# A change to a kernel

A Trainium2 kernel in Tile for eight cores. Each change is traced through the code before it is run; then its result is given, and at the end why.

## The inputs

From the reference program:

~~~python
kernel_name = 'mk_audio_tower_d1_tok_audfeat512_r4_ef332b'
~~~

The reference program's inputs, by name, type and shape, before any split over the cores:

~~~text
x: bfloat16 [8, 375, 23]
L0_tok_W: bfloat16 [128, 115]
L0_tok_b: bfloat16 [128]
L0_attn_ln_g: bfloat16 [128]
L0_attn_ln_b: bfloat16 [128]
L0_attn_w_qkv: bfloat16 [128, 1536]
L0_attn_w_out: bfloat16 [512, 128]
L0_attn_b_out: bfloat16 [128]
L0_attn_w_res: bfloat16 [8, 1, 33, 1]
L0_ffn_positions: bfloat16 [128, 128]
L0_ffn_scales: bfloat16 [128]
L0_ffn_value_weight: bfloat16 [128, 128, 128]
L0_ffn_out_W: bfloat16 [128, 128]
L0_ffn_out_b: bfloat16 [128]
~~~

## The kernel

This version passes the check below.

~~~python
import ml_dtypes
import numpy as np
import concourse.bass as bass
from concourse import mybir
from concourse.kernels.custom_comms.operand import get_peer_info
from concourse.libnrt import ArmIdentity
F = mybir.dt.float32
B = mybir.dt.bfloat16
H = mybir.dt.float16
ACT = mybir.ActivationFunctionType
ALU = mybir.AluOpType
AX = mybir.AxisListType
PAD = 13
N = 384
NTOK = 2968.0
EPS = 1e-5
HALVES = (slice(0, 64), slice(64, 128))
def input_shard_spec():
    return {"x": (("core_a", "core_b", "hbm"), None, None)}
def kernel(tc, ins, outs):
    nc = tc.nc
    out = outs[0]
    GROUP = [list(range(8))]
    PA = {ArmIdentity(k, n=128).logical: ArmIdentity(k, n=128).pa for k in range(128)}
    v, s, g, pe, sp = nc.vector, nc.scalar, nc.gpsimd, nc.tensor, nc.sync
    cn = np.zeros((128, 258), np.float32)
    for t in range(3):
        for p in range(128):
            pos_ = t * 128 + p
            if pos_ >= PAD:
                cn[p, t * 64 + pos_ // 6] = 1
    cn[:, 192:256] = np.array([sum(1 for k in range(6 * m, 6 * m + 6) if k >= PAD) / 6 for m in range(64)])
    cn[0:64, 256] = 1
    cn[64:128, 257] = 1
    cdram = nc.inline_tensor(cn.astype(ml_dtypes.bfloat16), name="ctab")
    sn = np.zeros((32, 3), np.float32)
    for r in range(8):
        for k in range(2):
            sn[r * 4 + k, 0] = 1 / NTOK
            sn[r * 4 + k, 1] = -1 / NTOK
            sn[r * 4 + 2 + k, 2] = 1 / NTOK
    sdram = nc.inline_tensor(sn, name="stab")
    def mm(o, l, r, start=True, stop=True, **k):
        return pe.matmul(o, l, r, start=start, stop=stop, **k)
    def quad(o, l, r, pairs, start=True, stop=True):
        for j, p in enumerate(pairs):
            for sl in HALVES:
                mm(o[sl, j, :], l(sl, p), r(sl, p), start=start, stop=stop, skip_group_check=True)
    ENG = mybir.EngineType
    with (
        nc.allow_low_precision(reason="fp32 inside, rounded once on output"),
        tc.manual_schedule(engines={ENG.SP, ENG.PE, ENG.DVE, ENG.Activation, ENG.Pool}),
        tc.sbuf_pool(name="cst", bufs=1) as cp,
        tc.sbuf_pool(name="wk", bufs=3) as wp,
        tc.sbuf_pool(name="pk", bufs=4) as kp,
        tc.sbuf_pool(name="yk", bufs=6) as yp,
        tc.psum_pool(name="psa", bufs=3) as pa,
        tc.psum_pool(name="psb", bufs=3) as pb,
        tc.psum_pool(name="psc", bufs=1) as pc,
        tc.tile_pool(name="dr", bufs=1, space=bass.MemoryType.DRAM) as dp,
    ):
        cnt = [0]
        jk = [None]
        def T(shape, dt, name):
            return cp.tile(shape, dt, name=name)
        def ps(name, shape=(128, 512), dt=F, tag="w"):
            cnt[0] += 1
            if tag == "j":
                jk[0] = None
            pool = {"w": pa, "y": pb, "z": pc, "j": pc}[tag]
            return pool.tile(list(shape), dt, name=f"{name}_{cnt[0]}", tag=tag)
        s.preload_act_table_set("natural_log_exp_and_others")
        xw = T([128, 3, 115], B, "xw")
        xin = ins["x"]
        sp.dma_start(out=xw[PAD:128, 0, :], in_=bass.AP(xin, 0, [[23, 115], [1, 115]]))
        sp.dma_start(out=xw[:, 1:3, :], in_=bass.AP(xin, 115 * 23, [[23, 128], [128 * 23, 2], [1, 115]]))
        tokW = T([128, 115], B, "tokW")
        s.dma_start(out=tokW[:], in_=ins["L0_tok_W"][:])
        cols = T([128, 3], B, "cols")
        s.dma_start(out=cols[:, 0:1], in_=ins["L0_tok_b"][:].unsqueeze(1))
        wqkv = T([128, 1536], B, "wqkv")
        sp.dma_start(out=wqkv[:], in_=ins["L0_attn_w_qkv"][:])
        pos = T([128, 128], B, "pos")
        sp.dma_start(out=pos[:], in_=ins["L0_ffn_positions"][:])
        oW = T([128, 128], B, "oW")
        sp.dma_start(out=oW[:], in_=ins["L0_ffn_out_W"][:])
        sel2 = T([32, 3], F, "sel2")
        sp.dma_start(out=sel2[:], in_=sdram[:])
        ct = T([128, 258], B, "ct")
        sp.dma_start(out=ct[:], in_=cdram[:])
        colg = T([128, 2], B, "colg")
        sp.dma_start(out=colg[:, 0:1], in_=ins["L0_attn_ln_g"][:].unsqueeze(1))
        sp.dma_start(out=colg[:, 1:2], in_=ins["L0_attn_ln_b"][:].unsqueeze(1))
        wres = T([8, 33], B, "wres")
        sp.dma_start(out=wres[:], in_=ins["L0_attn_w_res"][:].rearrange("h a k b -> h (a k b)"))
        wsrc = T([128, 512], B, "wsrc")
        v.memset(wsrc[:], 0.0)
        onesb = T([128, 128], B, "onesb")
        g.memset(onesb[:], 1.0)
        ident = T([128, 128], B, "ident")
        g.affine_select(ident[:], onesb[:], [[-1, 128]], ALU.is_equal, 0.0, base=0, channel_multiplier=1)
        v.memset(xw[0:PAD, 0, :], 0.0)
        zer = T([128, 1], F, "zer")
        v.memset(zer[:], 0.0)
        hr = T([128, N], F, "hr")
        v.memset(hr[:, 0:PAD], 0.0)
        xnT = T([128, N], B, "xnT")
        v.memset(xnT[:, 0:PAD], 0.0)
        idf = T([128, 128], F, "idf")
        v.tensor_copy(idf[:], ident[:])
        idh = T([128, 128], H, "idh")
        v.tensor_copy(idh[:], ident[:])
        eye = T([128, 64], H, "eye")
        for sl in HALVES:
            v.tensor_copy(eye[sl, :], ident[sl, sl])
        i275 = T([128, 64], H, "i275")
        v.tensor_scalar(i275[:], eye[:], 2.75, None, ALU.mult)
        i3p = T([128, 64], H, "i3p")
        v.tensor_scalar(i3p[:], eye[:], 3.375, None, ALU.mult)
        i3n = T([128, 64], H, "i3n")
        v.tensor_scalar(i3n[:], eye[:], -3.375, None, ALU.mult)
        onesf = T([2, 128], F, "onesf")
        g.memset(onesf[:], 1.0)
        epsc = T([128, 4], F, "epsc")
        g.memset(epsc[:, 0:1], EPS)
        g.memset(epsc[:, 1:2], EPS * EPS)
        g.memset(epsc[:, 2:3], 0.1)
        g.memset(epsc[:, 3:4], 1e-12)
        mone = T([128, 1], F, "mone")
        g.memset(mone[:], -1.0)
        wz = T([8, 287], B, "wz")
        g.memset(wz[:], 0.0)
        V = T([128, 8, 16, 128], B, "V")
        gat = T([128, 2, 8, 128], B, "gat")
        gat2 = T([64, 8, 256], B, "gat2")
        blk = T([8, 8, 64], B, "blk")
        g.affine_select(
            blk[:], onesb[0:8, 0:64].unsqueeze(1).to_broadcast([8, 8, 64]), [[-1, 8], [0, 64]], ALU.is_equal, 0.0,
            base=0, channel_multiplier=1,
        )
        sel = T([128, 24, 16, 8], B, "sel")
        selv = sel[:].rearrange("p a i j -> p a (i j)")
        idx = ident[:].rearrange("p (j d) -> p d j", d=16)
        idn = ident[:].rearrange("p (i g) -> p g i", g=8)
        cen = T([128, 128], B, "cen")
        g.tensor_scalar(cen[:], ident[:], -1.0 / 128, None, ALU.add)
        for i in range(13):
            g.tensor_copy(sel[:, 0:16, i, :], idx)
        def warm(n):
            for _ in range(n):
                if jk[0] is None:
                    jk[0] = ps("junk", tag="j")
                mm(jk[0][:, 0:128], wsrc[:, 0:128], wsrc[:, 0:128], skip_group_check=True)
        warm(28)
        HF = 192
        pT = ps("pT", (128, 512), B)
        pe.transpose(pT[0:115, 0:128], xw[:, 0, :], ident[:])
        pe.transpose(pT[0:115, 384:512], tokW[:], ident[:])
        for t in (1, 2):
            pe.transpose(pT[0:115, t * 128 : (t + 1) * 128], xw[:, t, :], ident[:])
        wxT = T([115, 512], B, "wxT")
        v.tensor_copy(wxT[:], pT[0:115, :])
        colf = T([128, 1], F, "colf")
        s.copy(colf[:], cols[:, 0:1])
        pha = ps("pha", (128, HF))
        phb = ps("phb", (128, HF))
        mm(phb[:], wxT[:, 384:512], wxT[:, HF:N])
        mm(pha[:], wxT[:, 384:512], wxT[:, 0:HF])
        junk = T([128, N], F, "junk")
        stat = T([128, 4], F, "stat")
        s.activation(hr[:, HF:N], phb[:], ACT.Relu, bias=colf[:], accum_out=stat[:, 0:1])
        s.activation(junk[:, HF:N], hr[:, HF:N], ACT.Square, accum_out=stat[:, 2:3])
        v.scalar_tensor_tensor(
            hr[:, PAD:HF], pha[:, PAD:HF], colf[:], zer[:].to_broadcast([128, HF - PAD]), ALU.add, ALU.max,
            accum_out=stat[:, 1:2],
        )
        v.scalar_tensor_tensor(
            junk[:, PAD:HF], hr[:, PAD:HF], 1.0, hr[:, PAD:HF], ALU.mult, ALU.mult, accum_out=stat[:, 3:4]
        )
        wT = T([128, 8, 128], B, "wT")
        pwT = []
        for q in range(2):
            pt_ = ps("pwT", (128, 512), B, tag="y")
            pwT.append(pt_)
            for p in range(4):
                pe.transpose(pt_[:, p * 128 : (p + 1) * 128], wqkv[:, (q * 4 + p) * 128 : (q * 4 + p + 1) * 128], ident[:])
        warm(8)
        pst = ps("pst", (4, 128))
        mm(pst[:], stat[:], idf[:])
        srow = T([4, 128], F, "srow")
        v.tensor_copy(srow[:], pst[:])
        arow = T([32, 128], F, "arow")
        with tc.collective(replica_groups=GROUP, shared_outs=[arow[:]], sems=1) as cc:
            inc = cc.remote_dma_broadcast_einops(arow[:], srow[:], remote_sem=cc.sems[0], repeat="R p f -> S (R p) f")
            cc.wait_inc(cc.sems[0], inc, acquire=[arow[:]])
        s.copy(wT[:, 4:8, :].rearrange("p a b -> p (a b)"), pwT[1][:])
        v.tensor_copy(wT[:, 0:4, :].rearrange("p a b -> p (a b)"), pwT[0][:])
        warm(14)
        psm = ps("psm", (128, 3))
        mm(psm[:], arow[:], sel2[:])
        mkq = T([128, 4, 2, 128], B, "mkq")
        mqk = T([128, 4, 2, 128], B, "mqk")
        pwm = []
        for a, b in ((4, 0), (0, 4)):
            for q, sl in enumerate(HALVES):
                pw = ps("pw", (128, 4, 128), tag="y") if len(pwm) < 3 else ps("pw", (128, 4, 128), tag="z")
                for p in range(4):
                    mm(pw[:, p, :], wT[sl, a + p, :], wT[sl, b + p, :])
                pwm.append(pw)
        bn = T([128, 5], F, "bn")
        v.tensor_copy(bn[:, 3:4], psm[:, 0:1])
        v.tensor_scalar(bn[:, 0:1], psm[:, 0:1], psm[:, 1:2], EPS, ALU.mult, ALU.add)
        s.activation(bn[:, 1:2], psm[:, 2:3], ACT.Ln, bias=bn[:, 0:1])
        s.activation(bn[:, 2:3], bn[:, 1:2], ACT.Exp, scale=-0.5)
        for dst, q, pw in ((mkq, 0, pwm[0]), (mkq, 1, pwm[1]), (mqk, 1, pwm[3])):
            s.copy(dst[:, :, q, :], pw[:])
        warm(16)
        hn = T([128, N], H, "hn")
        pht = [ps("pht", (128, 128), H) for t in range(3)]
        for t in range(3):
            v.tensor_scalar(
                hn[:, t * 128 : (t + 1) * 128], hr[:, t * 128 : (t + 1) * 128], bn[:, 3:4], bn[:, 2:3],
                ALU.subtract, ALU.mult,
            )
            pe.transpose(pht[t][:], hn[:, t * 128 : (t + 1) * 128], idh[:])
        wout = T([128, 4, 128], B, "wout")
        g.tensor_copy(wout[0:1, 0, 0:1], arow[0:1, 0:1])
        gf = T([128, 3], F, "gf")
        g.tensor_copy(gf[:, 0:2], colg[:])
        g.tensor_scalar(gf[:, 2:3], gf[:, 0:1], 1.0 / 6, None, ALU.mult)
        cntb = T([128, 64], F, "cntb")
        g.tensor_scalar(cntb[:], ct[:, 192:256], gf[:, 1:2], None, ALU.mult)
        sp.dma_start(out=wout[:], in_=ins["L0_attn_w_out"][:].rearrange("(a p) c -> p a c", p=128))
        wzd = dp.tile([8, 287], B, name="wzd")
        toep = T([128, 8, 160], B, "toep")
        g.tensor_copy(wz[:, 127:160], wres[:, ::-1])
        sp.dma_start(out=wzd[:], in_=wz[:])
        wzt = wzd[:]
        rows = T([128, 3, 128], B, "rows")
        sp.dma_start(out=rows[:, 0, :], in_=ins["L0_attn_b_out"][:].partition_broadcast(128))
        sp.dma_start(out=rows[:, 1, :], in_=ins["L0_ffn_scales"][:].partition_broadcast(128))
        sp.dma_start(out=rows[:, 2, :], in_=ins["L0_ffn_out_b"][:].partition_broadcast(128))
        sp.dma_start(out=toep[:], in_=bass.AP(wzt.tensor, wzt.offset, [[1, 128], [287, 8], [1, 160]]))
        for i in range(13, 16):
            g.tensor_copy(sel[:, 0:16, i, :], idx)
        for j in range(8):
            g.tensor_copy(sel[:, 16:24, :, j], idn)
        mv = T([128, 3, 2], F, "mv")
        st6 = T([128, 3, 6], F, "st6")
        lw = T([128, 12], F, "lw")
        xn = T([128, 3, 128], B, "xn")
        def lns(t):
            v.bn_stats(st6[:, t, :], pht[t][:])
        def lna(t):
            v.bn_aggr(mv[:, t, :], st6[:, t, :])
            s.activation(lw[:, t : t + 1], mv[:, t, 1:2], ACT.Ln, bias=epsc[:, 1:2], scale=1.0 + EPS)
            s.activation(lw[:, 3 + t : 4 + t], lw[:, t : t + 1], ACT.Exp, scale=-0.5)
        def lnx(t):
            v.tensor_scalar(xn[:, t, :], pht[t][:], mv[:, t, 0:1], lw[:, 3 + t : 4 + t], ALU.subtract, ALU.mult)
        lns(0), lna(0), lns(1), lna(1), lnx(0), lns(2), lna(2), lnx(1), lnx(2)
        s.copy(mqk[:, :, 0, :], pwm[2][:])
        posT = T([128, 128], B, "posT")
        pos0 = T([128, 128], B, "pos0")
        posq = T([128, 128], B, "posq")
        posb = T([128, 128], F, "posb")
        oWT = T([128, 128], B, "oWT")
        pf_ = ps("pT3", (128, 256), B, tag="y")
        pe.transpose(pf_[:, 0:128], pos[:], ident[:])
        pe.transpose(pf_[:, 128:256], oW[:], ident[:])
        warm(34)
        pxl = ps("pxl", (128, 64), tag="z")
        for t in range(3):
            mm(pxl[:], xn[:, t, :], ct[:, t * 64 : (t + 1) * 64], start=t == 0, stop=t == 2)
        xl = T([128, 64], B, "xl")
        v.scalar_tensor_tensor(xl[:], pxl[:], gf[:, 2:3], cntb[:], ALU.mult, ALU.add)
        hs = T([128, 3, 128], F, "hs")
        for t in range(3):
            s.copy(hs[:, t, :], pht[t][:])
        s.activation(lw[:, 6:9], mv[:, :, 1], ACT.Ln, bias=epsc[:, 0:1])
        s.activation(lw[:, 9:12], lw[:, 6:9], ACT.Exp, scale=-0.5)
        s.copy(pos0[:], pf_[:, 0:128])
        s.copy(oWT[:], pf_[:, 128:256])
        hx = T([128, 3, 128], F, "hx")
        def hx_t(t):
            g.tensor_scalar(hx[:, t, :], hs[:, t, :], mv[:, t, 0:1], lw[:, 9 + t : 10 + t], ALU.subtract, ALU.mult)
        hx_t(0)
        pxT = ps("pxT", (128, N), B)
        for t in range(3):
            pe.transpose(pxT[:, t * 128 : (t + 1) * 128], xn[:, t, :], ident[:])
        gm = T([128, 512], B, "gm")
        pg = [ps("pg", (128, 256), tag="y") for q in range(2)]
        for h in range(8):
            mm(pg[h // 4][:, (h % 4) * 64 : (h % 4) * 64 + 64], mkq[:, h // 2, h % 2, :], xl[:])
        v.tensor_scalar(gm[:, 0:256], pg[0][:], 0.125, None, ALU.mult)
        s.mul(gm[:, 256:512], pg[1][:], 0.125)
        hm = T([128, 512], B, "hm")
        phm = ps("phm")
        for h in range(8):
            mm(phm[:, h * 64 : (h + 1) * 64], mqk[:, h // 2, h % 2, :], xl[:])
        s.mul(hm[:], phm[:], 0.125)
        p2 = ps("p2", (128, 4, 64), tag="z")
        gv = gm[:].rearrange("p (a q m) -> p a q m", a=4, q=2)
        for q, sl in enumerate(HALVES):
            mm(p2[sl], xl[:], gv[:, :, q, :], skip_group_check=True)
        v.tensor_scalar(xnT[:, PAD:N], pxT[:, PAD:N], gf[:, 0:1], gf[:, 1:2], ALU.mult, ALU.add)
        xnR = T([128, N], B, "xnR")
        g.tensor_copy(xnR[:].rearrange("p (a b) -> p a b", a=3), xnT[:].rearrange("p (a b) -> p a b", a=3)[:, :, ::-1])
        sm = T([128, 16], F, "sm")
        v.tensor_reduce(sm[:, 0:4], p2[:], axis=AX.X, op=ALU.max, negate=True)
        e2 = T([128, 4, 64], H, "e2")
        for p in range(4):
            s.activation(e2[:, p, :], p2[:, p, :], ACT.Exp, bias=sm[:, p : p + 1], accum_out=sm[:, 4 + p : 5 + p])
        hx_t(1)
        hx_t(2)
        g.tensor_tensor(hx[:], hx[:], hs[:], op=ALU.add)
        vt = T([128, 3, 512], B, "vt")
        m3 = T([128, 8], F, "m3")
        e3r = T([128, 4, N], B, "e3r")
        e3 = T([128, 3, 512], B, "e3")
        r3 = T([128, 4], F, "r3")
        w3 = T([128, 4, 64], B, "w3")
        U = T([128, 4, 128], H, "U")
        m1 = T([128, 3, 8], B, "m1")
        m1T = T([8, 3, 128], B, "m1T")
        e1 = T([128, 3, 512], B, "e1")
        sq1 = T([128, 3, 8, 32], F, "sq1")
        a1 = T([128, 4, N], B, "a1")
        resT = T([128, 4, N], B, "resT")
        P_ = {}
        def tl(t):
            return slice(t * 128, (t + 1) * 128)
        def pv_mm(t):
            P_["v", t] = ps("pv", tag="j" if t == 1 else "w")
            mm(P_["v", t][:], xnR[:, tl(t)], wqkv[:, 1024:1536])
        def pv_ev(t):
            s.copy(vt[:, t, :], P_["v", t][:])
        def p3_mm(p):
            P_["3", p] = ps("p3", (128, N))
            mm(P_["3", p][:], hm[:, tl(p)], xnR[:])
        def p3_mx(p):
            v.tensor_reduce(m3[:, p : p + 1], P_["3", p][:], axis=AX.X, op=ALU.max, negate=True)
        def p3_ex(p):
            s.activation(
                e3r[:, p, :], P_["3", p][:], ACT.Exp, bias=m3[:, p : p + 1], accum_out=m3[:, 4 + p : 5 + p]
            )
        def e3_T(t):
            P_["e3", t] = ps("p3t", (128, 512), B)
            for p in range(4):
                pe.transpose(P_["e3", t][:, tl(p)], e3r[:, p, tl(t)], ident[:])
        def e3_ev(t, e):
            (s.copy if e else v.tensor_copy)(e3[:, t, :], P_["e3", t][:])
        def w3_mm(ps_):
            if "w3" not in P_:
                P_["w3"] = ps("pw3", (128, 4, 64))
            for p in ps_:
                for t in range(3):
                    for q, sl in enumerate(HALVES):
                        c0 = p * 128 + q * 64
                        mm(P_["w3"][sl, p, :], vt[:, t, c0 : c0 + 64], e3[:, t, c0 : c0 + 64], start=t == 0,
                           stop=t == 2, skip_group_check=True)
        def u_mm():
            P_["u"] = ps("pu0", (128, 4, 128))
            quad(P_["u"], lambda sl, p: w3[sl, p, :], lambda sl, p: wout[sl, p, :], range(4))
        def u_ev():
            v.tensor_tensor(U[:], P_["u"][:], r3[:].unsqueeze(2).to_broadcast([128, 4, 128]), op=ALU.mult)
        def p1_mm(t):
            P_["1", t] = ps("p1")
            mm(P_["1", t][:], xnT[:, tl(t)], gm[:], stop=False, skip_group_check=True)
        def p1_mx(t):
            v.tensor_reduce(
                m1[:, t, :], P_["1", t][:].rearrange("p (a b) -> p a b", a=8), axis=AX.X, op=ALU.max, negate=True
            )
        def p1_T(ts_):
            jk[0] = None
            P_["m"] = ps("pm", (8, 256), tag="j")
            for k, t in enumerate(ts_):
                mm(P_["m"][:, k * 128 : (k + 1) * 128], m1[:, t, :], ident[:])
        def p1_Te(ts_):
            v.tensor_copy(
                m1T[:, ts_[0] : ts_[-1] + 1, :].rearrange("p a b -> p (a b)"), P_["m"][:, 0 : len(ts_) * 128]
            )
        def p1_sub(t):
            mm(P_["1", t][:], m1T[:, t, :], blk[:].rearrange("p a b -> p (a b)"), start=False, skip_group_check=True)
        def e1_ex(t):
            s.activation(e1[:, t, :], P_["1", t][:], ACT.Exp)
            e1_sum(t)
        def e1_sum(t):
            src_ = e1[:, t, :].rearrange("p (a b) -> p a b", a=8)
            w_ = 32
            while w_:
                g.tensor_tensor(sq1[:, t, :, 0:w_], src_[:, :, 0:w_], src_[:, :, w_ : 2 * w_], op=ALU.add)
                src_ = sq1[:, t]
                w_ //= 2
        def e1_rec(t):
            e1v = e1[:, t, :].rearrange("p (a b) -> p a b", a=8)
            v.reciprocal(sq1[:, t, :, 1:2], sq1[:, t, :, 0:1])
            g.tensor_tensor(e1v, e1v, sq1[:, t, :, 1:2].to_broadcast([128, 8, 64]), op=ALU.mult)
        def a1_T(t):
            P_["a", t] = ps("pa1", (128, 4, 128), B)
            for p in range(4):
                pe.transpose(P_["a", t][:, p, :], e1[:, t, tl(p)], ident[:])
        def a1_ev(t):
            v.tensor_copy(a1[:, :, tl(t)], P_["a", t][:])
        def cv_mm(p):
            pr = P_["c", p] = ps("pr", (128, N), tag="j")
            for t in range(3):
                lo_c = max(0, t * 128 - 16)
                hi_c = min(N, t * 128 + 144)
                q0 = lo_c - (t * 128 - 16)
                for q, sl in enumerate(HALVES):
                    c0 = p * 128 + q * 64
                    mm(pr[sl, lo_c:hi_c], vt[:, t, c0 : c0 + 64], toep[:, 2 * p + q, q0 : q0 + hi_c - lo_c],
                       start=t == 0, stop=t == 2, skip_group_check=True)
        def cv_ev(p):
            s.copy(resT[:, p, :], P_["c", p][:])
        def ro_mm(t):
            n = 2 if t else 1
            P_["o", t] = ps("po", (128, n, 128))
            mm(P_["o", t][:], idf[:], hx[:, t : t + n, :], stop=False, skip_group_check=True)
            for k in range(n):
                for p in range(4):
                    mm(P_["o", t][:, k, :], resT[:, p, tl(t + k)], wout[:, p, :], start=False, stop=False,
                       skip_group_check=True)
        def po_mm(t):
            n = 2 if t else 1
            for k in range(n):
                for p in range(4):
                    mm(P_["o", t][:, k, :], a1[:, p, tl(t + k)], P[:, p, :], start=False, stop=p == 3,
                       skip_group_check=True)
        def fw_q():
            P_["q"] = ps("pq", (128, 256), tag="j")
            mm(P_["q"][:, 0:128], cen[:], pos0[:])
            mm(P_["q"][:, 128:256], onesb[:], posq[:])
        def fw_qe():
            s.mul(posT[:], P_["q"][:, 0:128], -2.0)
            s.copy(posb[:], P_["q"][:, 128:256])
            g.memset(gat[:], 0.0)
            g.memset(gat2[:], 0.0)
        bg = {
            "0A": lambda: (p3_mm(0), warm(4), p3_mx(0)),
            "0G": lambda: (p1_mm(2), warm(2)),
            "0B": lambda: (e1_ex(1), p3_ex(0), p1_mx(2)),
            "1A": lambda: (p3_mm(1), p1_T((2,)), p1_Te((2,)), p3_mx(1)),
            "1G": lambda: (p3_mm(2), p1_sub(2), warm(2)),
            "1B": lambda: (e1_ex(2), p3_ex(1), e1_rec(0), p3_mx(2)),
            "2A": lambda: (p3_mm(3), warm(2), s.activation(posq[:], pos0[:], ACT.Square)),
            "2G": lambda: (cv_mm(0),),
            "2B": lambda: (p3_ex(2), cv_ev(0), e1_rec(1), p3_mx(3)),
            "3A": lambda: (cv_mm(1),),
            "3G": lambda: (a1_T(0),),
            "3B": lambda: (p3_ex(3), cv_ev(1), a1_ev(0)),
            "4A": lambda: (cv_mm(2), a1_T(1), e1_rec(2), a1_ev(1)),
            "4G": lambda: (e3_T(0), e3_T(1)),
            "4B": lambda: (e3_ev(0, 1), cv_ev(2), e3_ev(1, 0)),
            "5A": lambda: (e3_T(2), cv_mm(3), e3_ev(2, 0)),
            "5G": lambda: (w3_mm(range(4)),),
            "5B": lambda: (s.copy(w3[:], P_["w3"][:]), cv_ev(3), v.reciprocal(r3[:], m3[:, 4:8])),
            "6A": lambda: (a1_T(2), u_mm(), a1_ev(2), u_ev()),
            "6G": lambda: (fw_q(), fw_qe(), ro_mm(0)),
        }
        p1_mm(0)
        p1_mm(1)
        p1_mx(0)
        p1_mx(1)
        pv_mm(0)
        pv_mm(1)
        pv_ev(0)
        pv_ev(1)
        v.reciprocal(sm[:, 8:12], sm[:, 4:8])
        rcol = T([128, 4, 2], H, "rcol")
        v.tensor_tensor(
            rcol[:],
            ct[:, 256:258].unsqueeze(1).to_broadcast([128, 4, 2]),
            sm[:, 8:12].unsqueeze(2).to_broadcast([128, 4, 2]),
            op=ALU.mult,
        )
        pcs = ps("pcs", (2, 256), tag="z")
        for p in range(4):
            mm(pcs[:, p * 64 : (p + 1) * 64], rcol[:, p, :], e2[:, p, :])
        an = T([128, 4, 64], H, "an")
        v.tensor_tensor(an[:], e2[:], sm[:, 8:12].unsqueeze(2).to_broadcast([128, 4, 64]), op=ALU.mult)
        v.tensor_reduce(sm[0:2, 12:13], pcs[:], axis=AX.X, op=ALU.max)
        cmd = T([2, 2], F, "cmd")
        v.tensor_scalar(cmd[:], idf[0:2, 0:2], sm[0:2, 12:13], None, ALU.mult)
        cmg = T([2, 16], F, "cmg")
        with tc.collective(replica_groups=GROUP, shared_outs=[cmg[:]], sems=1) as cc:
            inc = cc.remote_dma_broadcast_einops(cmg[:], cmd[:], remote_sem=cc.sems[0], repeat="R p f -> S p (R f)")
            cc.wait_inc(cc.sems[0], inc, acquire=[cmg[:]])
        paT = ps("paT", (128, 4, 64), H, tag="y")
        for p in range(4):
            for sl in HALVES:
                pe.transpose(paT[sl, p, :], an[sl, p, :], idh[sl, sl])
        g.tensor_tensor(hx[:], hx[:], rows[:, 0:1, :].to_broadcast([128, 3, 128]), op=ALU.add)
        aT = T([128, 4, 64], H, "aT")
        s.copy(aT[:], paT[:])
        p1_T((0, 1))
        pv_mm(2)
        p1_Te((0, 1))
        PR = ((0, 1), (2, 3))
        G16 = T([128, 4, 64], H, "G16")
        pG = []
        for q in range(2):
            pg_ = ps("pG", (128, 2, 64), tag="y")
            quad(pg_, lambda sl, p: aT[sl, p, :], lambda sl, p: aT[sl, p, :], PR[q])
            pG.append(pg_)
        v.tensor_copy(G16[:, 0:2, :], pG[0][:])
        s.copy(G16[:, 2:4, :], pG[1][:])
        pv_ev(2)
        warm(2)
        p1_sub(0)
        pGG = []
        for q in range(2):
            pg_ = ps("pGG", (128, 2, 64), tag="y")
            quad(pg_, lambda sl, p: G16[sl, p, :], lambda sl, p: G16[sl, p, :], PR[q])
            pGG.append(pg_)
        g.tensor_copy(V[0:1, 0:8, 0, 0:1], cmg[0:1, 0:8].unsqueeze(2))
        vsrc = ins["L0_ffn_value_weight"]
        for a in range(8):
            sp.dma_start(
                out=V[:, a].rearrange("p d e -> p (d e)"),
                in_=bass.AP(vsrc, a * 16384, [[131072, 16], [2048, 8], [1, 2048]]),
            )
        pcm = ps("pcm", (128, 16), tag="z")
        mm(pcm[:], onesf[:], cmg[:])
        p1_sub(1)
        warm(8)
        cv = T([128, 4], F, "cv")
        v.tensor_reduce(cv[:, 0:1], pcm[:], axis=AX.X, op=ALU.max)
        v.reciprocal(cv[:, 1:2], cv[:, 0:1])
        R = []
        gt = T([128, 4, 64], F, "gt")
        v.tensor_scalar(gt[:], G16[:], cv[:, 1:2], -3.5, ALU.mult, ALU.mult)
        v.tensor_tensor(cv[:, 3:4], cv[:, 1:2], cv[:, 1:2], op=ALU.mult)
        Y = []
        for q in range(2):
            y = yp.tile([128, 2, 64], H, name="Y", tag=f"Y{q}")
            s.activation(y[:], G16[:, 2 * q : 2 * q + 2, :], ACT.Copy, scale=cv[:, 1:2])
            Y.append(y)
        for q in range(2):
            r_ = yp.tile([128, 2, 64], H, name="R", tag=f"R{q}")
            v.scalar_tensor_tensor(r_[:], pGG[q][:], cv[:, 3:4], gt[:, 2 * q : 2 * q + 2, :], ALU.mult, ALU.add)
            R.append(r_)
        Z = yp.tile([128, 4, 64], H, name="Z", tag="Z")
        s.activation(Z[:], an[:], ACT.Copy, scale=cv[:, 1:2])
        e1_ex(0)
        def zfin(R, S, Z):
            pz = ps("pzz2", (128, 4, 64), tag="z")
            for sl in HALVES:
                mm(pz[sl], i3p[sl, :], Z[sl], start=True, stop=False, skip_group_check=True)
            for sl in HALVES:
                mm(pz[sl], i275[sl, :], S[sl], start=False, stop=False, skip_group_check=True)
            quad(pz, lambda sl, p: R[p // 2][sl, p % 2, :], lambda sl, p: S[sl, p, :], range(4), start=False)
            Zn = yp.tile([128, 4, 64], H, name="Z", tag="Z")
            s.mul(Zn[:], pz[:], 0.25)
            return Zn
        S = Rp = None
        for it in range(6):
            if it:
                Rp, R, pz = R, [], []
                for q in range(2):
                    p_ = ps("pz", (128, 2, 64), tag="y")
                    quad(p_, lambda sl, p: Y[q][sl, p, :], lambda sl, p: Y[q][sl, p, :], (0, 1))
                    pz.append(p_)
                for q in range(2):
                    r_ = yp.tile([128, 2, 64], H, name="R", tag=f"R{q}")
                    v.scalar_tensor_tensor(r_[:], Y[q][:], -3.5, pz[q][:], ALU.mult, ALU.add)
                    R.append(r_)
                Z = zfin(Rp, S, Z)
            Yn, p2_ = [], []
            if it == 5:
                bg["5A"]()
            if it < 5:
                for q in range(2):
                    p_ = ps("pz2", (128, 2, 64), tag="y")
                    for sl in HALVES:
                        mm(p_[sl], i3n[sl, :], Y[q][sl], start=True, stop=False, skip_group_check=True)
                    p2_.append(p_)
                bg[f"{it}A"]()
                for q in range(2):
                    for sl in HALVES:
                        mm(p2_[q][sl], i275[sl, :], R[q][sl], start=False, stop=False, skip_group_check=True)
                    quad(p2_[q], lambda sl, p: R[q][sl, p, :], lambda sl, p: R[q][sl, p, :], (0, 1), start=False)
                    y = yp.tile([128, 2, 64], H, name="Y", tag=f"Y{q}")
                    s.mul(y[:], p2_[q][:], -0.25)
                    Yn.append(y)
            pzz = ps("pzz", (128, 4, 64), tag="z")
            quad(pzz, lambda sl, p: Y[p // 2][sl, p % 2, :], lambda sl, p: Z[sl, p, :], range(4))
            bg[f"{it}G"]()
            S = yp.tile([128, 4, 64], H, name="S", tag="S")
            v.scalar_tensor_tensor(S[:], Z[:], 3.5, pzz[:], ALU.mult, ALU.subtract)
            bg[f"{it}B"]()
            Y = Yn
        bg["6A"]()
        Z = zfin(R, S, Z)
        bg["6G"]()
        P = T([128, 4, 128], B, "P")
        for q in range(2):
            pP = ps("pP", (128, 2, 128), tag="y")
            quad(pP, lambda sl, p: Z[sl, p, :], lambda sl, p: U[sl, p, :], PR[q])
            (s.copy if q else v.tensor_copy)(P[:, 2 * q : 2 * q + 2, :], pP[:])
        h2 = T([128, 3, 128], F, "h2")
        h2b = T([128, 3, 128], F, "h2b")
        mv2 = T([128, 3, 2], F, "mv2")
        st2 = T([128, 3, 6], F, "st2")
        f2 = T([128, 3, 8], F, "f2")
        xf = T([128, 3, 128], B, "xf")
        at = T([128, 3, 128], B, "at")
        XR = T([128, 3, 16, 128], B, "XR")
        AR = T([128, 3, 8, 128], B, "AR")
        xd = [dp.tile([128, 128], B, name=f"xd{t}") for t in range(3)]
        ad = [dp.tile([128, 128], B, name=f"ad{t}") for t in range(3)]
        h2h = T([128, 3, 128], B, "h2h")
        def rep_a(t, atT, tags, evs):
            cuts = (0, 1, 5, 8) if len(tags) == 3 else (0, 4, 8)
            for q, (a, b) in enumerate(zip(cuts, cuts[1:])):
                par = ps("par", (128, b - a, 128), tag=tags[q])
                for k in range(a, b):
                    mm(par[:, k - a, :], selv[:, 16 + k, :], atT)
                evs.append((AR[:, t, a:b, :], par))
        hT = T([128, 3, 128], B, "hT")
        xfT = T([128, 3, 128], B, "xfT")
        atT = T([128, 3, 128], B, "atT")
        dd = T([128, 3, 128], F, "dd")
        def head0():
            warm(6)
            po_mm(0)
            ro_mm(1)
            po = P_["o", 0][:, 0, :]
            v.tensor_copy(h2h[:, 0, :], po)
            v.bn_stats(st2[:, 0, :], po)
            v.bn_aggr(mv2[:, 0, :], st2[:, 0, :])
            pxf = ps("pxf", (128, 128), B, tag="y")
            pe.transpose(pxf[:], h2h[:, 0, :], ident[:])
            po_mm(1)
            v.tensor_copy(hT[:, 0, :], pxf[:])
            pd = ps("pd", (128, 128), tag="z")
            mm(pd[:], hT[:, 0, :], posT[:])
            s.activation(f2[:, 0, 0:1], mv2[:, 0, 1:2], ACT.Ln, bias=epsc[:, 0:1])
            s.activation(f2[:, 0, 1:2], f2[:, 0, 0:1], ACT.Exp, scale=-0.5)
            v.tensor_scalar(f2[:, 0, 7:8], mv2[:, 0, 1:2], EPS, None, ALU.add)
            v.reciprocal(f2[:, 0, 2:3], f2[:, 0, 7:8])
            v.tensor_scalar(f2[:, 0, 3:4], f2[:, 0, 2:3], mv2[:, 0, 1:2], 128.0, ALU.mult, ALU.mult)
            b_h2()
            warm(8)
            v.scalar_tensor_tensor(dd[:, 0, :], pd[:], f2[:, 0, 1:2], posb[:], ALU.mult, ALU.add)
            v.tensor_scalar(dd[:, 0, :], dd[:, 0, :], f2[:, 0, 3:4], 1e-12, ALU.add, ALU.max)
            v.tensor_scalar(xf[:, 0, :], po, mv2[:, 0, 0:1], f2[:, 0, 1:2], ALU.subtract, ALU.mult)
            b_T()
            warm(4)
            pxf = ps("pxf", (128, 128), B, tag="y")
            pe.transpose(pxf[:], xf[:, 0, :], ident[:])
            s.activation(dd[:, 0, :], dd[:, 0, :], ACT.Ln)
            s.activation(dd[:, 0, :], dd[:, 0, :], ACT.Exp, scale=0.5)
            v.tensor_copy(xfT[:, 0, :], pxf[:])
            v.tensor_tensor(h2b[:, 0, :], po, rows[:, 2, :], op=ALU.add)
            s.activation(dd[:, 0, :], dd[:, 0, :], ACT.Ln, bias=epsc[:, 2:3])
            s.activation(dd[:, 0, :], dd[:, 0, :], ACT.Exp, scale=-1.0)
            b_bn()
            warm(5)
            pxr = []
            for q in range(4):
                pxr.append(ps("pxr", (128, 4, 128), tag="y" if q == 3 else "w"))
                for k in range(4):
                    mm(pxr[q][:, k, :], selv[:, q * 4 + k, :], xfT[:, 0, :])
            v.tensor_tensor(dd[:, 0, :], dd[:, 0, :], rows[:, 1, :], op=ALU.mult)
            v.tensor_reduce(f2[:, 0, 4:5], dd[:, 0, :], axis=AX.X, op=ALU.max, negate=True)
            b_hT()
            s.activation(at[:, 0, :], dd[:, 0, :], ACT.Exp, bias=f2[:, 0, 4:5], accum_out=f2[:, 0, 5:6])
            v.tensor_copy(XR[:, 0, 0:4, :], pxr[0][:])
            v.tensor_copy(XR[:, 0, 4:8, :], pxr[1][:])
            s.copy(XR[:, 0, 8:12, :], pxr[2][:])
            b_pd()
            warm(9)
            pat = ps("pat", (128, 128), B)
            pe.transpose(pat[:], at[:, 0, :], ident[:])
            v.tensor_copy(atT[:, 0, :], pat[:])
            s.copy(XR[:, 0, 12:16, :], pxr[3][:])
            b_xf()
            evs = []
            warm(8)
            rep_a(0, atT[:, 0, :], ("y", "w", "w"), evs)
            b_d2(1)
            v.tensor_copy(evs[0][0], evs[0][1][:])
            for o_, i_ in evs[1:]:
                s.copy(o_, i_[:])
            b_xT()
            b_xe()
        def b_h2():
            s.copy(h2[:, 1:3, :], P_["o", 1][:])
            s.copy(h2h[:, 1:3, :], P_["o", 1][:])
        def b_T():
            P_["hT"] = ps("phT", (128, 2, 128), B, tag="y")
            for k in range(2):
                pe.transpose(P_["hT"][:, k, :], h2h[:, 1 + k, :], ident[:])
        def b_bn():
            for t in (1, 2):
                v.bn_stats(st2[:, t, :], h2[:, t, :])
            for t in (1, 2):
                v.bn_aggr(mv2[:, t, :], st2[:, t, :])
            g.tensor_scalar(f2[:, 1:3, 7:8], mv2[:, 1:3, 1:2], EPS, None, ALU.add)
            g.tensor_tensor(f2[:, 1:3, 2:3], f2[:, 1:3, 7:8], mone[:].unsqueeze(1).to_broadcast([128, 2, 1]), op=ALU.pow)
            g.tensor_tensor(f2[:, 1:3, 3:4], f2[:, 1:3, 2:3], mv2[:, 1:3, 1:2], op=ALU.mult)
            g.tensor_scalar(f2[:, 1:3, 3:4], f2[:, 1:3, 3:4], 128.0, None, ALU.mult)
        def b_hT():
            s.copy(hT[:, 1:3, :], P_["hT"][:])
            s.activation(f2[:, 1:3, 0:1], mv2[:, 1:3, 1:2], ACT.Ln, bias=epsc[:, 0:1])
            s.activation(f2[:, 1:3, 1:2], f2[:, 1:3, 0:1], ACT.Exp, scale=-0.5)
            g.tensor_tensor(f2[:, 1:3, 6:7], f2[:, 1:3, 1:2], mv2[:, 1:3, 0:1], op=ALU.mult)
            g.tensor_scalar(f2[:, 1:3, 6:7], f2[:, 1:3, 6:7], -1.0, None, ALU.mult)
            g.tensor_tensor(
                h2b[:, 1:3, :], h2[:, 1:3, :], rows[:, 2:3, :].to_broadcast([128, 2, 128]), op=ALU.add
            )
        def b_pd():
            P_["pd"] = ps("pd", (128, 2, 128), tag="z")
            for k in range(2):
                mm(P_["pd"][:, k, :], hT[:, 1 + k, :], posT[:])
        def b_xf():
            for t in (1, 2):
                s.activation(xf[:, t, :], h2[:, t, :], ACT.Identity, bias=f2[:, t, 6:7], scale=f2[:, t, 1:2])
        def b_xT():
            P_["xT"] = ps("pxT", (128, 2, 128), B)
            for k in range(2):
                pe.transpose(P_["xT"][:, k, :], xf[:, 1 + k, :], ident[:])
        def b_xe():
            s.copy(xfT[:, 1:3, :], P_["xT"][:])
            for t in (1, 2):
                sp.dma_start(out=xd[t][:], in_=xfT[:, t, :])
                xdt = xd[t][:]
                sp.dma_start(
                    out=XR[:, t].rearrange("p d e -> p (d e)"),
                    in_=bass.AP(xdt.tensor, xdt.offset, [[0, 16], [2048, 8], [1, 2048]]),
                )
        def b_d2(t):
            v.scalar_tensor_tensor(dd[:, t, :], P_["pd"][:, t - 1, :], f2[:, t, 1:2], posb[:], ALU.mult, ALU.add)
        def b_ln():
            d_ = dd[:, 1:3, :]
            for t in (1, 2):
                s.activation(dd[:, t, :], dd[:, t, :], ACT.Relu, bias=f2[:, t, 3:4])
            s.activation(d_, d_, ACT.Ln, bias=epsc[:, 3:4])
            s.activation(d_, d_, ACT.Exp, scale=0.5)
            s.activation(d_, d_, ACT.Ln, bias=epsc[:, 2:3])
            s.activation(d_, d_, ACT.Exp, scale=-1.0)
        def b_mx():
            d_ = dd[:, 1:3, :]
            v.tensor_tensor(d_, d_, rows[:, 1:2, :].to_broadcast([128, 2, 128]), op=ALU.mult)
            v.tensor_reduce(f2[:, 1:3, 4:5], d_, axis=AX.X, op=ALU.max, negate=True)
            for t in (1, 2):
                s.activation(at[:, t, :], dd[:, t, :], ACT.Exp, bias=f2[:, t, 4:5], accum_out=f2[:, t, 5:6])
        def b_aT():
            P_["aT"] = ps("paT", (128, 128), B, tag="z")
            pe.transpose(P_["aT"][:], at[:, 1, :], ident[:])
            s.copy(atT[:, 1, :], P_["aT"][:])
        def b_aT2():
            s.activation(at[:, 2, :], at[:, 2, :], ACT.Copy, scale=f2[:, 2, 6:7])
            P_["aT"] = ps("paT", (128, 128), B, tag="z")
            pe.transpose(P_["aT"][:], at[:, 2, :], ident[:])
            s.copy(atT[:, 2, :], P_["aT"][:])
            sp.dma_start(out=ad[2][:], in_=atT[:, 2, :])
            adt = ad[2][:]
            sp.dma_start(
                out=AR[:, 2].rearrange("p d e -> p (d e)"),
                in_=bass.AP(adt.tensor, adt.offset, [[1024, 16], [0, 8], [1, 1024]]),
            )
        def b_py():
            P_["py2"] = ps("py2", (64, 2, 128), tag="y")
            for k in range(2):
                mm(P_["py2"][:, k, :], idf[:, k::2], h2b[:, 2, :], start=k == 0, stop=False, skip_group_check=True)
        def b_ar():
            evs = []
            rep_a(1, atT[:, 1, :], ("w", "w"), evs)
            for o_, i_ in evs:
                s.copy(o_, i_[:])
        def b_rz():
            v.reciprocal(f2[:, :, 6:7], f2[:, :, 5:6])
        C0 = (12, 0, 0)
        def prod(t, ng):
            c = C0[t]
            pr_ = kp.tile([128, 16, 128], B, name="prod", tag="prod")
            P_["pr", t, ng] = pr_
            cuts = (0, 5, 13) if t == 0 and ng == 0 else (0, 13)
            for a, b in zip(cuts, cuts[1:]):
                v.tensor_tensor(
                    pr_[:, a:b, c:], XR[:, t, a:b, c:], AR[:, t, ng : ng + 1, c:].to_broadcast([128, b - a, 128 - c]),
                    op=ALU.mult,
                )
            g.tensor_tensor(
                pr_[:, 13:16, c:], XR[:, t, 13:16, c:], AR[:, t, ng : ng + 1, c:].to_broadcast([128, 3, 128 - c]),
                op=ALU.mult,
            )
        def mats(t, ng):
            c = C0[t]
            if ng == 0:
                P_["pf", t] = ps("pf", (128, 128), tag="y")
            for dg in range(16):
                mm(P_["pf", t][:, c:], V[:, ng, dg, :], P_["pr", t, ng][:, dg, c:], start=ng == 0 and dg == 0,
                   stop=ng == 7 and dg == 15)
        def fin1(t):
            c = C0[t]
            fT = P_["fT", t] = wp.tile([128, 128], B, name="fT", tag="fT")
            if c:
                g.memset(fT[:, 0:c], 0.0)
            s.copy(fT[:, c:], P_["pf", t][:, c:])
        def fin2(t):
            if t == 2:
                for k in range(2):
                    mm(P_["py2"][:, k, :], P_["fT", t][:, k::2], oWT[:], start=False, stop=True, skip_group_check=True)
                v.tensor_copy(gat2[:, 0].rearrange("p (k c) -> p k c", k=2), P_["py2"][:])
                return
            py = ps("py", (128, 128), tag="y")
            mm(py[:], P_["fT", t][:], oWT[:])
            v.scalar_tensor_tensor(gat[:, t, 0], py[:], f2[:, t, 6:7], h2b[:, t, :], ALU.mult, ALU.add)
        OUTS = ((0, 115), (115, 243), (243, 371))
        with tc.collective(replica_groups=GROUP, shared_outs=[gat[:], gat2[:]], sems=3) as cc:
            first_send = [True]
            def send(t):
                all_ = gat[:, t] if t < 2 else gat2[:]
                for arm in tc.SwitchCoreId([mybir.EngineType.Pool], n=128):
                    r = arm.logical % 8
                    root = arm.logical - r
                    if r:
                        info = get_peer_info(arm.pa, PA[root])
                        cc.remote_dma(
                            all_[:, r],
                            all_[:, 0],
                            remote_sem=cc.sems[t],
                            pid=info.peer_pid,
                            routing_id=info.peer_routing_id,
                            dma_engine_mask=info.peer_dma_mask,
                        )
                    else:
                        if first_send[0]:
                            cc.wait_entry_barrier(synchronizes=[])
                        n_in = sum(
                            bin(get_peer_info(PA[root + q], arm.pa).peer_dma_mask).count("1") for q in range(1, 8)
                        )
                        cc.wait_inc(cc.sems[t], n_in, acquire=[all_])
                first_send[0] = False
                a, b = OUTS[t]
                if t < 2:
                    sp.dma_start(
                        out=out[:, a:b, :].rearrange("r t c -> t r c"), in_=gat[PAD if t == 0 else 0 : 128, t]
                    )
                else:
                    sp.dma_start(out=out[:, a:b, :].rearrange("r (p k) c -> p r (k c)", k=2), in_=gat2[:])
            head0()
            dv = {0: (lambda: b_d2(2), b_ln), 3: (b_mx,), 5: (b_rz,)}
            pl = {4: (b_aT,), 5: (b_ar,), 8: (b_aT2,), 21: (b_py,)}
            seq = [(t, ng) for t in range(3) for ng in range(8)]
            AHEAD = 3
            for i in range(len(seq) + AHEAD):
                if i >= AHEAD:
                    t, ng = seq[i - AHEAD]
                    mats(t, ng)
                    for f in pl.get(i - AHEAD, ()):
                        f()
                    if t and ng == 0:
                        fin1(t - 1)
                    if t and ng == 1:
                        fin2(t - 1)
                        send(t - 1)
                if i < len(seq):
                    prod(*seq[i])
                    for f in dv.get(i, ()):
                        f()
            fin1(2)
            fin2(2)
            send(2)
~~~

## The check

Each version is built for the chip and then run in the instruction-level simulator with its race detector on. The run must end, and the outputs must be finite and agree with the reference within bounds. A version can fail by a data race, a semaphore race, a deadlock, NaN or inf, wrong values, a read of memory that it has not written, or a refusal by the build. The simulator fills memory that was never written with NaN and refuses most reads of bytes that still belong to an earlier tile. Tile gives a tile its slot at its first write; tiles of one tag take their slots in the order in which the code first writes them, while other ready work may be reordered; a deadlock over slots is found when the kernel is built.

## Change 1, to the kernel above

~~~diff
--- before.py
+++ after.py
@@ -151,7 +151,7 @@
                 if jk[0] is None:
                     jk[0] = ps("junk", tag="j")
                 mm(jk[0][:, 0:128], wsrc[:, 0:128], wsrc[:, 0:128], skip_group_check=True)
-        warm(28)
+        warm(25)
         HF = 192
         pT = ps("pT", (128, 512), B)
         pe.transpose(pT[0:115, 0:128], xw[:, 0, :], ident[:])
@@ -214,7 +214,7 @@
         s.activation(bn[:, 2:3], bn[:, 1:2], ACT.Exp, scale=-0.5)
         for dst, q, pw in ((mkq, 0, pwm[0]), (mkq, 1, pwm[1]), (mqk, 1, pwm[3])):
             s.copy(dst[:, :, q, :], pw[:])
-        warm(16)
+        warm(12)
         hn = T([128, N], H, "hn")
         pht = [ps("pht", (128, 128), H) for t in range(3)]
         for t in range(3):
@@ -257,7 +257,7 @@
             s.activation(lw[:, 3 + t : 4 + t], lw[:, t : t + 1], ACT.Exp, scale=-0.5)
         def lnx(t):
             v.tensor_scalar(xn[:, t, :], pht[t][:], mv[:, t, 0:1], lw[:, 3 + t : 4 + t], ALU.subtract, ALU.mult)
-        lns(0), lna(0), lns(1), lna(1), lnx(0), lns(2), lna(2), lnx(1), lnx(2)
+        lns(0), lna(0), lns(1), lna(1), lns(2), lna(2), lnx(0), lnx(1), lnx(2)
         s.copy(mqk[:, :, 0, :], pwm[2][:])
         posT = T([128, 128], B, "posT")
         pos0 = T([128, 128], B, "pos0")
@@ -298,6 +298,7 @@
         for h in range(8):
             mm(phm[:, h * 64 : (h + 1) * 64], mqk[:, h // 2, h % 2, :], xl[:])
         s.mul(hm[:], phm[:], 0.125)
+        s.activation(posq[:], pos0[:], ACT.Square)
         p2 = ps("p2", (128, 4, 64), tag="z")
         gv = gm[:].rearrange("p (a q m) -> p a q m", a=4, q=2)
         for q, sl in enumerate(HALVES):
@@ -437,26 +438,27 @@
             g.memset(gat[:], 0.0)
             g.memset(gat2[:], 0.0)
         bg = {
-            "0A": lambda: (p3_mm(0), warm(4), p3_mx(0)),
-            "0G": lambda: (p1_mm(2), warm(2)),
-            "0B": lambda: (e1_ex(1), p3_ex(0), p1_mx(2)),
-            "1A": lambda: (p3_mm(1), p1_T((2,)), p1_Te((2,)), p3_mx(1)),
-            "1G": lambda: (p3_mm(2), p1_sub(2), warm(2)),
-            "1B": lambda: (e1_ex(2), p3_ex(1), e1_rec(0), p3_mx(2)),
-            "2A": lambda: (p3_mm(3), warm(2), s.activation(posq[:], pos0[:], ACT.Square)),
-            "2G": lambda: (cv_mm(0),),
-            "2B": lambda: (p3_ex(2), cv_ev(0), e1_rec(1), p3_mx(3)),
-            "3A": lambda: (cv_mm(1),),
-            "3G": lambda: (a1_T(0),),
-            "3B": lambda: (p3_ex(3), cv_ev(1), a1_ev(0)),
-            "4A": lambda: (cv_mm(2), a1_T(1), e1_rec(2), a1_ev(1)),
-            "4G": lambda: (e3_T(0), e3_T(1)),
-            "4B": lambda: (e3_ev(0, 1), cv_ev(2), e3_ev(1, 0)),
-            "5A": lambda: (e3_T(2), cv_mm(3), e3_ev(2, 0)),
-            "5G": lambda: (w3_mm(range(4)),),
-            "5B": lambda: (s.copy(w3[:], P_["w3"][:]), cv_ev(3), v.reciprocal(r3[:], m3[:, 4:8])),
-            "6A": lambda: (a1_T(2), u_mm(), a1_ev(2), u_ev()),
+            "0A": lambda: (p3_mm(1), p3_mx(0), p3_mx(1)),
+            "0G": lambda: (),
+            "0B": lambda: (p3_ex(0), cv_ev(0)),
+            "1A": lambda: (p3_mm(2), p3_mx(2)),
+            "1G": lambda: (p3_mm(3),),
+            "1B": lambda: (p3_ex(1), p3_ex(2)),
+            "2A": lambda: (p1_mm(2), p3_mx(3)),
+            "2G": lambda: (cv_mm(1),),
+            "2B": lambda: (p3_ex(3), cv_ev(1), e1_rec(0)),
+            "3A": lambda: (e3_T(0), p1_mx(2)),
+            "3G": lambda: (e3_T(1),),
+            "3B": lambda: (e3_ev(0, 1), e3_ev(1, 1), e1_rec(1)),
+            "4A": lambda: (p1_T((2,)), e3_T(2), p1_Te((2,)), e3_ev(2, 0)),
+            "4G": lambda: (p1_sub(2), w3_mm(range(4))),
+            "4B": lambda: (s.copy(w3[:], P_["w3"][:]), e1_ex(2), v.reciprocal(r3[:], m3[:, 4:8])),
+            "5A": lambda: (cv_mm(2), u_mm(), u_ev()),
+            "5G": lambda: (a1_T(0),),
+            "5B": lambda: (cv_ev(2), a1_ev(0)),
+            "6A": lambda: (a1_T(1), cv_mm(3), cv_ev(3), a1_ev(1)),
             "6G": lambda: (fw_q(), fw_qe(), ro_mm(0)),
+            "7": lambda: (e1_rec(2), a1_T(2), a1_ev(2)),
         }
         p1_mm(0)
         p1_mm(1)
@@ -506,8 +508,8 @@
         v.tensor_copy(G16[:, 0:2, :], pG[0][:])
         s.copy(G16[:, 2:4, :], pG[1][:])
         pv_ev(2)
-        warm(2)
         p1_sub(0)
+        e1_ex(0)
         pGG = []
         for q in range(2):
             pg_ = ps("pGG", (128, 2, 64), tag="y")
@@ -523,7 +525,9 @@
         pcm = ps("pcm", (128, 16), tag="z")
         mm(pcm[:], onesf[:], cmg[:])
         p1_sub(1)
-        warm(8)
+        p3_mm(0)
+        warm(2)
+        cv_mm(0)
         cv = T([128, 4], F, "cv")
         v.tensor_reduce(cv[:, 0:1], pcm[:], axis=AX.X, op=ALU.max)
         v.reciprocal(cv[:, 1:2], cv[:, 0:1])
@@ -542,7 +546,7 @@
             R.append(r_)
         Z = yp.tile([128, 4, 64], H, name="Z", tag="Z")
         s.activation(Z[:], an[:], ACT.Copy, scale=cv[:, 1:2])
-        e1_ex(0)
+        e1_ex(1)
         def zfin(R, S, Z):
             pz = ps("pzz2", (128, 4, 64), tag="z")
             for sl in HALVES:
@@ -598,6 +602,7 @@
             pP = ps("pP", (128, 2, 128), tag="y")
             quad(pP, lambda sl, p: Z[sl, p, :], lambda sl, p: U[sl, p, :], PR[q])
             (s.copy if q else v.tensor_copy)(P[:, 2 * q : 2 * q + 2, :], pP[:])
+        bg["7"]()
         h2 = T([128, 3, 128], F, "h2")
         h2b = T([128, 3, 128], F, "h2b")
         mv2 = T([128, 3, 2], F, "mv2")
~~~

### Trace

1. Hunks in order.
 - `warm(28)`→`warm(25)` and `warm(16)`→`warm(12)`: junk matmuls, tag "j".
 - The LN sequence: `lns(2), lna(2)` move before `lnx(0)`; touches `st6`, `mv`, `lw`, `pht`.
 - `posq` Square moves up to just after `s.mul(hm...)`.
 - The `bg` table is rewritten: the order of `p3_*`, `p1_*`, `cv_*`, `e3_*`, `w3`, `u` and `a1_*`, PSUM tags "w" and "j", and a new key "7".
 - `warm(2)` is removed before `p1_sub(0)`, and `e1_ex(0)` now follows it.
 - `warm(8)` becomes `p3_mm(0)`, `warm(2)`, `cv_mm(0)`.
 - `e1_ex(1)` stands where `e1_ex(0)` stood.
 - `bg["7"]()` is called after the P matmuls.

2. Capacity. `psa` gives "w" 3 banks, `psb` gives "y" 3, and `psc` gives "z" 1 and "j" 1: 8 banks of 2 KiB, the whole PSUM partition. The five engines listed in `manual_schedule` are taken to run in written order. If at every allocation fewer tiles of the tag are still awaiting a last access written later than there are slots, no slot cycle can form. Must a tile take the slot of the tile three earlier? In the passing kernel the "w" run is p1_0, p1_1, pv0, pv2, and p1_0 is last read by `e1_ex(0)` long after `pv_mm(2)`. A fixed rotation would have locked there, so any free slot serves.

3. LN hunk. `lnx(0)` reads `mv[:,0]` and `lw[:,3]`, written by `lna(0)`; `lns(2)` reads `pht[2]`, written by a PE transpose earlier. Each `lnx(t)` still follows its own `lna(t)`, and the three `pht` tiles stay live until the `hs` copies as before. The order of writers and readers holds.

4. `posq`. Is `pos0` written before the moved Square? `s.copy(pos0[:], pf_[:, 0:128])` stands before `hx_t(0)`, well ahead of it. The sole reader is `mm(P_["q"][:, 128:256], onesb[:], posq[:])` in 6G. Square was already used on `junk`, on ScalarE, SBUF to SBUF. Closed.

5. "w" before the loop.
 - `p1_mm(0)`, `p1_mm(1)`, `pv_mm(0)`: three live; `pv_ev(0)` frees one.
 - `pv_mm(2)`: p1_0, p1_1, pv2, three. `pv_ev(2)` frees one.
 - `p1_sub(0)`, then `e1_ex(0)` reads p1_0 for the last time.
 - `p3_mm(0)`: p1_1, p3_0, two.
 - `e1_ex(1)` after the first Z frees p1_1, once `p1_sub(1)` has run; that matmul is written earlier.
 `m1T` for t=0,1 comes from `p1_Te((0, 1))`, ahead of both subs.

6. "w" in trips 0 to 2.
 - 0A: `p3_mm(1)` makes p3_0, p3_1. `p3_mx(0)` and `p3_mx(1)` write `m3`. 0B: `p3_ex(0)` frees p3_0.
 - 1A: `p3_mm(2)` makes two. 1G: `p3_mm(3)` makes p3_1, p3_2, p3_3, exactly three. 1B: `p3_ex(1)`, `p3_ex(2)` free two; their maxima come from 0A and 1A.
 - 2A: `p1_mm(2)` makes p3_3, p1_2; `p3_mx(3)`. 2B: `p3_ex(3)` frees p3_3.

7. "w" in trips 3 to 5 and after.
 - 3A: `e3_T(0)` makes p1_2, e3_0; all four `e3r` strips were written by 2B. 3G: `e3_T(1)` makes three. 3B frees both e3 tiles.
 - 4A: `e3_T(2)` makes two, and `e3_ev(2, 0)` frees it. 4G: `p1_sub(2)`, then w3 makes p1_2, w3. 4B: the w3 copy and `e1_ex(2)` empty the tag.
 - 5A: u alone, freed by `u_ev`. 5G/5B: `a1_T(0)`, `a1_ev(0)`. 6A: `a1_T(1)`, freed by `a1_ev(1)`.
 - 6G: `ro_mm(0)` makes po_0. "7": `a1_T(2)` makes two, freed by `a1_ev(2)`. `head0` then opens po_1 as before.
 The count never passes three.

8. Tag "j", one slot, the riskier one. `p1_T((0, 1))` makes m, read by `p1_Te((0, 1))`. `ps` with tag "j" resets `jk[0]` to None, so `warm(2)` makes a new junk tile instead of writing into a dead one. Then `cv_mm(0)` takes the slot and holds it until `cv_ev(0)` in 0B. Would any "j" allocation fall between? From `cv_mm(0)` to 0B the code has `yp` tiles, "z", "y" and 0A/0G; 0A lost its `warm(4)`, 0G is empty, and `zfin` uses "z". None. Afterwards: cv1 2G→2B, m 4A→`p1_Te` in 4A, cv2 5A→5B, cv3 inside 6A, pq inside 6G, then junk in `head0`. Each is drained before the next.

9. `cv_mm(0)` moved up: are its inputs there? It reads all three `vt` blocks; the last is `pv_ev(2)`, written before `p1_sub(0)`. `toep` is filled by an sp DMA written before the LN stage. `resT` is allocated before `bg`. In its bank, t=0 starts each half over columns 0:144, t=1 adds onto 112:272 with no start, so the accumulation is as before. The Trainium skill's PSUM page says a start clears bits only in that bank and the written quadrants, so other tiles' open groups are untouched. That matters for p1_2, open from 2A to 4G, and for `p2_`; each is in its own bank.

10. Softmax path. `p1_mx(2)` (3A) precedes `p1_T((2,))` (4A), then `p1_Te`, then `p1_sub(2)` (4G), then `e1_ex(2)` (4B). `e1_rec(0)` in 2B precedes `a1_T(0)` in 5G; `e1_rec(1)` in 3B precedes `a1_T(1)` in 6A; `e1_rec(2)` in "7" precedes `a1_T(2)`. No block is transposed unnormalised, and each is normalised once. Did `e1_ex(1)` go missing or double? It left 0B and appears once before the loop; likewise `e1_ex(0)`.

11. Readers at the end. `u_mm` needs `w3` (4B) and `wout`; `u_ev` needs `r3` from 4B, after all `m3[:,4:8]` sums. `ro_mm(0)` reads all of `resT` for t=0: `cv_ev(0..3)` are in 0B, 2B, 5B, 6A. `po_mm(0)` and `po_mm(1)` in `head0` read `a1` for t=0,1,2, the last written by "7", which is called before `head0`. `U` is ready before P.

12. Engine neighbours. Pool receives `e1_sum(0)` ahead of the `V` gate copy that reads `cmg`; this only adds earlier work whose input is `e1`. The `gat` memsets in `fw_qe` remain before the last collective, and "7" adds a Pool multiply on `e1` only. Pool operands of the moved pieces, `e1` and `sq1`, are SBUF, so the ban on Pool touching PSUM is kept. The removed blocks are junk matmuls and carry no wait that other code uses.

13. Keys "0A" to "5B", "6A", "6G", "7" all exist; 0G returns an empty tuple. No shape changes and no SBUF growth.

14. Weighing: no stage lost a writer, no tag overflows, and the arithmetic is unchanged. The riskiest new access is the cv0 tile held across trip 0 in the single "j" slot, closed by `"0B": lambda: (p3_ex(0), cv_ev(0))` with no "j" use before it. The forecast is a pass.

Verdict before the run: it passes the check (chance of passing: 92 in 100).

### Result

The version passed the check.

## Why change 1 passed

A near version deadlocked:

~~~text
concourse.bass_interp.DeadlockException: Deadlock detected!
Tile junk_38_609 (needed by I-610, InstMatmult from kernel.py::44) is waiting for a slot of tag 'j' of pool 'psc' (bufs=1); all of that tag's slots are held by pr_37_602.
If the tiles on a line above must be live at the same time, raise bufs= for their tag or give some of them another tag.
Core 0, ins I-611, InstMatmult from kernel.py::44 deadlocked waiting for instruction I-610, InstMatmult from kernel.py::44 to start in instruction I-611
Core 0, ins I-636, InstMatmult from kernel.py::44 deadlocked waiting for instruction I-611, InstMatmult from kernel.py::44 to start in instruction I-636
[cut]
~~~

From that version to this one:

~~~diff
--- before.py
+++ after.py
@@ -439,6 +439,6 @@
             g.memset(gat2[:], 0.0)
         bg = {
-            "0A": lambda: (p3_mm(1), p3_mx(0), p3_mx(1), warm(2)),
-            "0G": lambda: (warm(2),),
+            "0A": lambda: (p3_mm(1), p3_mx(0), p3_mx(1)),
+            "0G": lambda: (),
             "0B": lambda: (p3_ex(0), cv_ev(0)),
             "1A": lambda: (p3_mm(2), p3_mx(2)),
@@ -527,6 +527,6 @@
         p1_sub(1)
         p3_mm(0)
+        warm(2)
         cv_mm(0)
-        warm(2)
         cv = T([128, 4], F, "cv")
         v.tensor_reduce(cv[:, 0:1], pcm[:], axis=AX.X, op=ALU.max)
~~~

The easiest place to break is the single "j" slot: `tc.psum_pool(name="psc", bufs=1)`. `cv_mm(0)` now takes it before the loop and holds it until `cv_ev(0)` in "0B".

The line that keeps it right is `warm(2)` standing before `cv_mm(0)`. Its junk tile is finished with when `pr` needs the slot, and the empty "0G" and the shortened "0A" ask for no "j" tile until "0B".

In the near version `warm(2)` followed `cv_mm(0)`. `ps` sets `jk[0] = None` for tag "j", so that `warm` asked for a new tile: `junk_38_609` waits while the slot is "held by pr_37_602". I-611 waits for I-610, and I-636 for I-611, so PE stops. The printed order gives the rest, which the message cuts (likely): `cv_ev(0)` on ScalarE follows `s.mul(y[:], p2_[q][:], -0.25)`, which needs later PE matmuls.

Swapping the two lines alone would not do. `cv_mm(0)` leaves `jk[0]` None, so the old `warm(2)` in "0A" would ask for "j" ahead of those matmuls (not run).

The deciding rule, from the message and the code: a tag's tiles live together cannot exceed `bufs`.

On a chip. No chip run of this version is shown, and a pass in the simulator leaves that open.

The trace in hindsight. The forecast was right. Step 8 decided it: it found the `jk[0]` reset, the finished junk tile and the hold until "0B".

Step 9 is false in "t=1 adds onto 112:272": t=0 wrote 0:144, so it adds on 112:144 and first-writes 144:272. Step 12 is false in "a Pool multiply on `e1` only": it also reads `sq1[:, t, :, 1:2]`. Neither touches the outcome.

Steps 5 to 7 recount correctly at three "w" tiles at most. Step 2's reading that any free slot serves was an inference; the pass agrees with it. The pass settles the slot doubts when the kernel is built and the ordering doubts in the simulator.

To carry over. When a tile of a one-slot tag is moved to live longer, list every later request for that tag up to its last reader, including filler helpers whose cached tile the allocator resets.
